# A change to a kernel

A Trainium2 kernel in Tile for eight cores. Each change is traced through the code before it is run; then its result is given, and at the end why.

## The inputs

From the reference program:

~~~python
kernel_name = 'mk_xattn_ffn_d2_seqx_r8_916309'
~~~

The reference program's inputs, by name, type and shape, before any split over the cores:

~~~text
x: bfloat16 [32, 64, 128]
ctx_1024: bfloat16 [32, 64, 128]
L0_xattn_Wq: bfloat16 [128, 128]
L0_xattn_bq: bfloat16 [128]
L0_xattn_Wk: bfloat16 [128, 128]
L0_xattn_bk: bfloat16 [128]
L0_xattn_Wv: bfloat16 [128, 128]
L0_xattn_bv: bfloat16 [128]
L0_xattn_Wo: bfloat16 [128, 128]
L0_xattn_bo: bfloat16 [128]
L0_ffn_w_gate: bfloat16 [128, 8]
L0_ffn_w_g: bfloat16 [8, 128, 176]
L0_ffn_w_u: bfloat16 [8, 128, 176]
L0_ffn_w_d: bfloat16 [8, 176, 128]
L1_xattn_Wq: bfloat16 [128, 128]
L1_xattn_bq: bfloat16 [128]
L1_xattn_Wk: bfloat16 [128, 128]
L1_xattn_bk: bfloat16 [128]
L1_xattn_Wv: bfloat16 [128, 128]
L1_xattn_bv: bfloat16 [128]
L1_xattn_Wo: bfloat16 [128, 128]
L1_xattn_bo: bfloat16 [128]
L1_ffn_gate_w: bfloat16 [128, 8]
L1_ffn_W1: bfloat16 [8, 128, 512]
L1_ffn_b1: bfloat16 [8, 512]
L1_ffn_W2: bfloat16 [8, 512, 128]
L1_ffn_b2: bfloat16 [8, 128]
~~~

## The kernel

This version passes the check below.

~~~python
import contextlib
import numpy as np
import concourse.bass as bass
from concourse import mybir
ACT = mybir.ActivationFunctionType
ALU = mybir.AluOpType
AX = mybir.AxisListType
BF = mybir.dt.bfloat16
F16 = mybir.dt.float16
F32 = mybir.dt.float32
U32 = mybir.dt.uint32
EPS = 1e-5
FILL = {1: 14, 4: 1, 25: 2, 153: 8, 154: 2, 158: 1, 167: 8, 211: 2, 222: 12, 229: 2, 238: 2, 340: 2, 352: 1, 366: 4, 367: 3, 376: 2}
PE_ORDER = (
    (1, 1), (0, 1), (2, 5), (8, 1), (7, 1), (11, 1), (9, 2), (12, 5), (151, 1), (113, 1), (25, 4), (17, 8), (29,
    8), (45, 8), (37, 8), (53, 8), (73, 12), (61, 12), (85, 28), (115, 8), (147, 4), (114, 1), (123, 24), (153,
    1), (152, 1), (154, 15), (173, 7), (169, 4), (180, 2), (191, 1), (182, 1), (200, 3), (183, 8), (192, 8),
    (207, 4), (203, 4), (212, 3), (211, 1), (215, 7), (226, 3), (222, 4), (236, 2), (330, 1), (238, 1), (229,
    7), (239, 12), (252, 8), (251, 1), (260, 31), (292, 1), (291, 1), (293, 1), (302, 12), (294, 8), (322, 8),
    (314, 8), (332, 8), (331, 1), (364, 1), (340, 24), (366, 6), (365, 1), (372, 9), (387, 4), (381, 2), (400,
    4), (412, 4), (383, 4), (425, 4), (391, 5), (442, 4), (396, 4), (408, 4), (421, 4), (438, 4), (404, 4),
    (454, 4), (416, 5), (466, 4), (434, 4), (450, 4), (478, 4), (429, 1), (462, 4), (474, 4), (430, 4), (486,
    4), (446, 4), (458, 4), (470, 4), (482, 4), (490, 12),
)
DVE_ORDER = (
    (4, 2), (1, 2), (0, 1), (3, 1), (6, 1), (8, 1), (7, 1), (9, 2), (14, 1), (11, 1), (15, 1), (12, 2), (17, 3),
    (16, 1), (20, 1), (22, 1), (21, 1), (23, 2), (26, 1), (25, 1), (28, 1), (27, 1), (29, 1), (31, 1), (30, 1),
    (32, 1), (36, 1), (33, 3), (37, 2), (41, 1), (40, 1), (39, 1), (44, 1), (42, 1), (45, 1), (43, 1), (48, 1),
    (47, 1), (46, 1), (50, 1), (53, 1), (49, 1), (56, 1), (52, 1), (51, 1), (58, 1), (55, 1), (60, 1), (54, 1),
    (57, 1), (62, 1), (59, 1), (61, 1), (64, 1), (63, 1), (66, 1), (65, 1), (67, 2), (70, 1), (69, 1), (71, 2),
    (74, 1), (76, 1), (73, 1), (77, 1), (79, 1), (75, 1), (78, 1), (81, 1), (80, 1), (82, 5), (88, 1), (91, 1),
    (93, 1), (87, 1), (96, 1), (89, 1), (98, 1), (90, 1), (92, 1), (100, 1), (102, 1), (94, 2), (97, 1), (99,
    1), (103, 1), (101, 1), (104, 5),
)
ACT_ORDER = (
    (0, 2), (4, 1), (2, 2), (5, 14), (24, 2), (22, 1), (19, 1), (23, 1), (20, 2), (26, 6), (37, 1), (32, 1),
    (38, 1), (33, 4), (39, 11), (53, 2), (50, 3), (56, 1), (55, 1), (57, 3), (61, 1), (64, 1), (60, 1), (62, 1),
    (66, 1), (68, 1), (63, 1), (65, 1), (67, 1), (69, 4),
)
POOL_ORDER = (
    (4, 1), (2, 1), (0, 1), (38, 1), (1, 1), (37, 1), (6, 1), (3, 1), (7, 1), (9, 1), (5, 1), (8, 1), (27, 1),
    (14, 1), (18, 1), (13, 1), (15, 2), (32, 3), (31, 1), (36, 1), (30, 1), (28, 2), (10, 1), (24, 2), (21, 1),
    (23, 1), (35, 1), (26, 1), (11, 1), (19, 1), (12, 1), (22, 1), (20, 1), (17, 1), (39, 1),
)
def input_shard_spec():
    eight = ("core_a", "core_b", "hbm")
    return {"x": (eight, None, None), "ctx_1024": (eight, None, None)}
def _consts():
    p = np.arange(128)
    mv = np.zeros((128, 2, 32), np.float16)
    for i in range(2):
        for c in range(32):
            mv[:, i, c] = (c // 8) == 2 * i + p // 64
    m8 = np.zeros((128, 8), np.float16)
    for j in range(8):
        m8[:, j] = (p // 8) % 8 == j
    return np.ascontiguousarray(np.concatenate([mv.reshape(128, 64), m8], axis=1))
def kernel(tc, ins, outs):
    nc = tc.nc
    mask_d = nc.inline_tensor(_consts(), name="masks")
    out = outs[0]
    NC0, NC1 = 11, 32
    RS8 = float(1.0 / np.sqrt(8.0))
    with contextlib.ExitStack() as es:
        cp = es.enter_context(tc.sbuf_pool(name="cp", bufs=1))
        cur = [0]
        class PerStream:
            def __init__(self, name, bufs):
                self.pools = [es.enter_context(tc.sbuf_pool(name=f"{name}{t}", bufs=bufs)) for t in range(2)]
            def tile(self, shape, dt, name):
                return self.pools[cur[0]].tile(shape, dt, name=f"{name}q{cur[0]}", tag=name)
        wk = PerStream("wk", 4)
        hp_ = PerStream("hp", 3)
        hq_ = PerStream("hq", 8)
        pres = es.enter_context(tc.psum_pool(name="pres", bufs=1))
        pools = [es.enter_context(tc.psum_pool(name=f"pst{t}", bufs=3)) for t in range(2)]
        npe = [0]
        fills, banks = {}, {}
        def fill(out):
            name = out.tensor.name
            bank, fresh = banks[name]
            banks[name] = (bank, False)
            fills[npe[0]] = [
                nc.tensor.matmul(bank, lhsT=wz[:, 0:128], rhs=wz[:, 0:bank.shape[1]], start=fresh, stop=True,
                                 skip_group_check=True).ins for _ in range(FILL.get(npe[0], 0))]
            npe[0] += 1
        def mm(out, **kw):
            fill(out)
            return nc.tensor.matmul(out, **kw)
        def tr(out, in_, ident_):
            fill(out)
            return nc.tensor.transpose(out, in_, ident_)
        def big(t, shape, dt, name):
            raw = pools[t].tile([128, 512], F32, name=f"{name}s{t}", tag=f"big{t}")
            banks[raw[:].tensor.name] = (raw[:, 0:256], True)
            n = int(np.prod(shape[1:]))
            v = raw[:, 0:n] if dt == F32 else raw[:].bitcast(dt)[:, 0:n]
            return v if len(shape) == 2 else v.rearrange("p (a b) -> p a b", a=shape[1])
        wz = cp.tile([128, 256], BF, name="wz")
        nc.vector.memset(wz[:], 0.0)
        epst = cp.tile([128, 1], F32, name="epst")
        nc.vector.memset(epst[:], EPS)
        x_sb = cp.tile([128, 2, 128], BF, name="x_sb")
        ctx_sb = cp.tile([128, 2, 128], BF, name="ctx_sb")
        c16 = cp.tile([128, 128], F16, name="c16t")
        msk = cp.tile([128, 72], F16, name="msk")
        wn = [cp.tile([128, 4, 128], BF, name=f"wn{l}") for l in range(2)]
        bro = [cp.tile([128, 4, 128], BF, name=f"bro{l}") for l in range(2)]
        for l in range(2):
            nc.vector.memset(bro[l][:], 0.0)
        ones = cp.tile([128, 256], BF, name="ones")
        nc.vector.memset(ones[:], 1.0)
        wgate = [cp.tile([128, 8], BF, name=f"wgate{l}") for l in range(2)]
        gbc = cp.tile([128, 8], BF, name="gbc")
        wg = cp.tile([128, 8, 176], BF, name="wg")
        wu = cp.tile([128, 8, 176], BF, name="wu")
        wd = cp.tile([128, NC0, 128], BF, name="wd")
        w1 = cp.tile([128, 8, 512], BF, name="w1")
        w1b = cp.tile([128, 8, 512], BF, name="w1b")
        w1e = cp.tile([128, 8, 512], BF, name="w1e")
        w2 = cp.tile([128, NC1, 128], BF, name="w2")
        b2s = cp.tile([128, 128], BF, name="b2s")
        nc.vector.memset(c16[:], 0.0)
        nc.gpsimd.affine_select(out=c16[:], in_=c16[:], pattern=[[-1, 128]], compare_op=ALU.not_equal, fill=1.0, base=0,
                                channel_multiplier=1)
        nc.gpsimd.memset(b2s[:], 0.0)
        mhalf = cp.tile([128, 1], F32, name="mhalf")
        nc.gpsimd.memset(mhalf[:], -0.5)
        tokview = lambda a: a.rearrange("b s d -> (b s) d").rearrange("(t p) d -> p t d", p=128)
        ld = nc.sync.dma_start
        def ld_w(l, i, n, q=ld):
            return q(out=wn[l][:, i, :], in_=ins[f"L{l}_xattn_{n}"][:, :])
        def ld_b(l, i, n, q=ld):
            return q(out=bro[l][0:1, i, :], in_=ins[f"L{l}_xattn_{n}"].rearrange("(o d) -> o d", o=1))
        ld(out=x_sb[:], in_=tokview(ins["x"]))
        ld(out=ctx_sb[:], in_=tokview(ins["ctx_1024"]))
        first = []
        nc.gpsimd.dma_start(out=msk[:], in_=mask_d[:, :])
        ld_w(0, 0, "Wk")
        ld_w(0, 1, "Wq")
        ld_b(0, 0, "bk")
        ld_b(0, 1, "bq")
        ld_w(0, 2, "Wv")
        ld_b(0, 2, "bv")
        ld_w(0, 3, "Wo")
        ld_b(0, 3, "bo")
        ld(out=wgate[0][:], in_=ins["L0_ffn_w_gate"][:, :])
        ld(out=wg[:], in_=ins["L0_ffn_w_g"].rearrange("e d m -> d e m"))
        for i, n in enumerate(("Wk", "Wq", "Wv", "Wo")):
            ld_w(1, i, n)
        ld(out=wu[:], in_=ins["L0_ffn_w_u"].rearrange("e d m -> d e m"))
        for i, n in enumerate(("bk", "bq", "bv", "bo")):
            ld_b(1, i, n)
        ld(out=wd[:], in_=ins["L0_ffn_w_d"].rearrange("e m d -> (e m) d").rearrange("(p c) d -> p c d", p=128))
        W1 = ins["L1_ffn_W1"]
        for q in range(2):
            ld(out=w1[:, 4 * q:4 * q + 4, :], in_=W1[4 * q:4 * q + 4].rearrange("e d f -> d e f"))
            ld(out=w1b[:, 4 * q:4 * q + 4, :],
               in_=W1[4 * q:4 * q + 4, 127:128, :].rearrange("e o f -> o e f").to_broadcast([128, 4, 512]))
        ld(out=w1e[127:128, :, :], in_=ins["L1_ffn_b1"].rearrange("(o e) f -> o e f", o=1))
        ld(out=wgate[1][:], in_=ins["L1_ffn_gate_w"][:, :])
        ld(out=gbc[:], in_=ins["L1_ffn_gate_w"][127:128, :].to_broadcast([128, 8]))
        ld(out=b2s[0:128:16, :], in_=ins["L1_ffn_b2"][:, :])
        ld(out=w2[:], in_=ins["L1_ffn_W2"].rearrange("e m d -> (e m) d").rearrange("(p c) d -> p c d", p=128))
        ident = c16[:]
        mv = msk[:, 0:64].rearrange("p (i c) -> p i c", i=2)
        m8 = cp.tile([128, 8, 64], F16, name="m8")
        nc.gpsimd.tensor_copy(out=m8[:], in_=msk[:, 64:72].unsqueeze(2).to_broadcast([128, 8, 64]))
        id32 = cp.tile([128, 128], F32, name="id32")
        nc.gpsimd.tensor_copy(out=id32[:], in_=ident)
        v4 = [cp.tile([128, 16, 2, 32], F16, name=f"v4_{l}") for l in range(2)]
        nc.gpsimd.memset(v4[0][:], 0.0)
        kb = [cp.tile([128, 4, 64], F16, name=f"kb{l}") for l in range(2)]
        k8 = [cp.tile([128, 4, 8, 64], F16, name=f"k8_{l}") for l in range(2)]
        wT = [cp.tile([128, 4, 128], BF, name=f"wT{l}") for l in range(2)]
        xres = [pres.tile([128, 512], F32, name=f"xres{t}") for t in range(2)]
        for t in range(2):
            banks[xres[t][:].tensor.name] = (xres[t][:, 0:128], True)
        def res(t):
            return xres[t][:, 0:128]
        def acc(t, lhsT, rhs, start=False):
            return mm(res(t), lhsT=lhsT, rhs=rhs, start=start, stop=True, skip_group_check=True)
        seen = {"x0": [], "s": [], "x1": [], "g": []}
        pre = {}
        def preload(ph, prev, name):
            with contextlib.ExitStack() as e2:
                for i in (seen[prev] if prev else first):
                    e2.enter_context(tc.issue_after(i.ins))
                pre[ph] = nc.scalar.preload_act_table_set(name)
        def act(ph, **kw):
            with tc.issue_after(pre[ph].ins):
                i = nc.scalar.activation(**kw)
            seen[ph].append(i)
        def layernorm(src, xn, ncol, mode):
            st = wk.tile([128, 6], F32, name="st")
            ag = wk.tile([128, 2], F32, name="ag")
            rstd = wk.tile([128, 1], F32, name="rstd")
            nc.vector.bn_stats(out=st[:], in_=src)
            yield
            nc.vector.bn_aggr(out=ag[:], in_=st[:])
            ve = wk.tile([128, 1], F32, name="ve")
            yield
            if mode != "P":
                act(mode, out=ve[:], in_=ag[:, 1:2], func=ACT.Ln, bias=epst[:])
                act(mode, out=rstd[:], in_=ve[:], func=ACT.Exp, scale=-0.5)
            else:
                nc.vector.tensor_scalar_add(out=ve[:], in0=ag[:, 1:2], scalar1=EPS)
                nc.gpsimd.tensor_tensor(out=rstd[:], in0=ve[:], in1=mhalf[:], op=ALU.pow)
            yield
            nc.vector.tensor_scalar(out=xn[:, 0:ncol], in0=src[:, 0:ncol], scalar1=ag[:, 0:1], scalar2=rstd[:],
                                    op0=ALU.subtract, op1=ALU.mult)
        def w_prep(l, t, a, eng):
            pw = big(t, [128, 2, 128], F32, "pw")
            for i in range(2):
                mm(pw[:, i, :], lhsT=wn[l][:, 2 * a + i, :], rhs=ident, start=True, stop=True)
            eng(out=wT[l][:, 2 * a:2 * a + 2, :], in_=pw[:])
        def k_prep(l, t):
            pk = big(t, [128, 256], F32, "pk")
            mm(pk[:], lhsT=bro[l][:, 0, :], rhs=ones[:], start=True, stop=False)
            mm(pk[:], lhsT=wT[l][:, 0, :], rhs=ctxT[:], start=False, stop=True)
            nc.scalar.copy(out=kb[l][:], in_=pk[:].rearrange("p (b k) -> p b k", b=4))
        def k_mask(l, t):
            if l == 0:
                nc.vector.tensor_tensor(out=k8[l][:, 2 * t:2 * t + 2, :, :],
                                        in0=kb[l][:, 2 * t:2 * t + 2, :].unsqueeze(2).to_broadcast([128, 2, 8, 64]),
                                        in1=m8[:].unsqueeze(1).to_broadcast([128, 2, 8, 64]), op=ALU.mult)
                return
            for b in (2 * t, 2 * t + 1):
                for j in (0, 4):
                    nc.gpsimd.tensor_tensor(out=k8[l][:, b, j:j + 4, :],
                                            in0=kb[l][:, b, :].unsqueeze(1).to_broadcast([128, 4, 64]),
                                            in1=m8[:, j:j + 4, :], op=ALU.mult)
        def v_prep(l, t, engs):
            pv = big(t, [128, 4, 128], F32, "pv")
            mm(pv[:], lhsT=ones[:, 0:128], rhs=bro[l][:, 2, :].unsqueeze(1).to_broadcast([128, 4, 128]),
                             start=True, stop=False, skip_group_check=True)
            for b in range(4):
                for u in range(2):
                    mm(pv[64 * u:64 * u + 64, b, :], lhsT=ctxT[:, 64 * b:64 * b + 64], rhs=wT[l][:, 2, :],
                                     start=False, stop=True, skip_group_check=True)
            for i in range(2):
                for u in range(2):
                    c = 8 * (2 * i + u)
                    eng = nc.scalar.copy if engs[2 * i + u] == "A" else nc.vector.tensor_copy
                    eng(out=v4[l][64 * u:64 * u + 64, :, i, c:c + 8],
                        in_=pv[64 * u:64 * u + 64].rearrange("p b (g c) -> p (b g) c", g=4)[:, :, c:c + 8])
        def attention(l, t, src, mode):
            xn = wk.tile([128, 128], F16, name="xn")
            yield from layernorm(src, xn, 128, mode)
            pt = big(t, [128, 128], F16, "pt")
            tr(pt[:], xn[:], ident)
            yield
            xnT = wk.tile([128, 128], F16, name="xnTa")
            nc.vector.tensor_copy(out=xnT[:], in_=pt[:])
            pq = big(t, [128, 128], F32, "pq")
            mm(pq[:], lhsT=bro[l][:, 1, :], rhs=ones[:, 0:128], start=True, stop=False)
            mm(pq[:], lhsT=wT[l][:, 1, :], rhs=xnT[:], start=False, stop=True)
            yield
            qT = wk.tile([128, 128], F16, name="qT")
            nc.vector.tensor_copy(out=qT[:], in_=pq[:])
            yield
            nm = wk.tile([128, 2, 8], F16, name="nm")
            p = wk.tile([128, 8, 128], F16, name="p")
            Ss = []
            for G in range(2):
                S = big(t, [128, 8, 64], F32, "S")
                Ss.append(S)
                for b2 in range(2):
                    mm(S[64 * b2:64 * b2 + 64, :, :],
                                     lhsT=qT[64 * G:64 * G + 64, 64 * b2:64 * b2 + 64],
                                     rhs=k8[l][64 * G:64 * G + 64, 2 * t + b2, :, :], start=True, stop=True)
            def scores_t(G):
                ST = big(t, [128, 4, 128], F32, "ST")
                first = True
                for i in range(4):
                    for b2 in range(2):
                        mm(ST[:, i, 64 * b2:64 * b2 + 64],
                                         lhsT=k8[l][64 * G:64 * G + 64, 2 * t + b2, 2 * i:2 * i + 2, :],
                                         rhs=qT[64 * G:64 * G + 64, 64 * b2:64 * b2 + 64], start=first, stop=False,
                                         skip_group_check=True)
                        first = False
                return ST
            def sub_max(G, ST):
                for i in range(4):
                    for u in range(2):
                        c = 2 * i + u
                        im = mm(ST[64 * u:64 * u + 64, i, :], lhsT=nm[:, G, c:c + 1].to_broadcast([128, 64]),
                                         rhs=ident, start=False, stop=True, skip_group_check=True)
                act(("x0", "x1")[l], out=p[:, 4 * G:4 * G + 4, :], in_=ST[:], func=ACT.Exp, scale=RS8)
            def pv(G, od):
                for g in (2 * G, 2 * G + 1):
                    for i in range(2):
                        h = 2 * g + i
                        mm(od[32 * g:32 * g + 32, 1, :], lhsT=mv[:, i, :], rhs=p[:, h, :], start=(i == 0),
                                         stop=(i == 1), skip_group_check=True)
                    for b2 in range(2):
                        for i in range(2):
                            h = 2 * g + i
                            io = mm(od[32 * g:32 * g + 32, 0, 64 * b2:64 * b2 + 64],
                                             lhsT=v4[l][:, 4 * (2 * t + b2) + g, i, :],
                                             rhs=p[:, h, 64 * b2:64 * b2 + 64], start=False, stop=(i == 1),
                                             skip_group_check=True)
                return io
            ST0 = scores_t(0)
            yield
            nc.vector.tensor_reduce(out=nm[:, 0, :], in_=Ss[0][:], axis=AX.X, op=ALU.max, negate=True)
            sub_max(0, ST0)
            ST1 = scores_t(1)
            yield
            nc.vector.tensor_reduce(out=nm[:, 1, :], in_=Ss[1][:], axis=AX.X, op=ALU.max, negate=True)
            sub_max(1, ST1)
            yield
            od = big(t, [128, 2, 128], F32, "od")
            pv(0, od)
            yield
            pv(1, od)
            lnd = wk.tile([128, 128], F32, name="lnd")
            rd = wk.tile([128, 128], F32, name="rd")
            act(("x0", "x1")[l], out=lnd[:], in_=od[:, 1, :], func=ACT.Ln)
            act(("x0", "x1")[l], out=rd[:], in_=lnd[:], func=ACT.Exp, scale=-1.0)
            yield
            oT = wk.tile([128, 128], F16, name="oT")
            nc.vector.tensor_tensor(out=oT[:], in0=od[:, 0, :], in1=rd[:], op=ALU.mult)
            acc(t, ones[:, 0:128], bro[l][:, 3, :])
            acc(t, oT[:], wT[l][:, 3, :])
            yield
        def top2(lg):
            mx = wk.tile([128, 8], F32, name="mx")
            nc.vector.max(out=mx[:], in_=lg[:])
            return mx
        def bias_mask(ph, lg, mx):
            nb = wk.tile([128, 1], F32, name="nb")
            nc.vector.tensor_scalar(out=nb[:], in0=mx[:, 0:1], scalar1=mx[:, 1:2], scalar2=-0.5, op0=ALU.add, op1=ALU.mult)
            th = wk.tile([128, 8], F32, name="th")
            act(ph, out=th[:], in_=lg[:], func=ACT.Tanh, bias=nb[:])
            hm = wk.tile([128, 8], F32, name="hm")
            nc.vector.tensor_scalar(out=hm[:], in0=lg[:], scalar1=mx[:, 1:2], scalar2=0.5, op0=ALU.is_ge, op1=ALU.mult)
            return th, hm
        def gates(t, th, hm):
            gr = wk.tile([128, 8, 16], F16, name="gr")
            nc.vector.scalar_tensor_tensor(out=gr[:], in0=th[:].unsqueeze(2).to_broadcast([128, 8, 16]), scalar=1.0,
                                           in1=hm[:].unsqueeze(2).to_broadcast([128, 8, 16]), op0=ALU.add, op1=ALU.mult)
            pg = big(t, [128, 128], F32, "pg")
            mm(pg[:], lhsT=gr[:], rhs=ident, start=True, stop=True)
            return pg
        def gate_copy(pg):
            G = wk.tile([128, 128], BF, name="G")
            nc.vector.tensor_copy(out=G[:], in_=pg[:])
            return G
        def bc(G, n):
            return G[:].unsqueeze(1).to_broadcast([128, n, 128])
        def ffn0(t, mode):
            xn = wk.tile([128, 128], F32, name="xn32")
            yield from layernorm(res(t), xn, 128, mode)
            pt = big(t, [128, 128], F32, "pt32")
            tr(pt[:], xn[:], id32[:])
            yield
            xnT = wk.tile([128, 128], F16, name="xnT")
            xnT32 = wk.tile([128, 128], F32, name="xnT32")
            nc.vector.tensor_copy(out=xnT[:], in_=pt[:])
            nc.scalar.copy(out=xnT32[:], in_=pt[:])
            wgv = wg[:].rearrange("p e m -> p (e m)").rearrange("p (q c) -> p c q", c=NC0)
            wuv = wu[:].rearrange("p e m -> p (e m)").rearrange("p (q c) -> p c q", c=NC0)
            GRP = ((0, 4), (4, 4), (8, 3))
            def up(wv, j, name):
                c0, n = GRP[j]
                ps = big(t, [128, 4, 128], F32, name)
                for c in range(n):
                    mm(ps[:, c, :], lhsT=wv[:, c0 + c, :], rhs=xnT[:], start=True, stop=True)
                return ps
            def silu(j, pg_):
                n = GRP[j][1]
                sl = hp_.tile([128, 4, 128], BF, name="s")
                act("s", out=sl[:, 0:n, :], in_=pg_[:, 0:n, :], func=ACT.Silu)
                return sl
            def mul_u(j, sl, pu_):
                n = GRP[j][1]
                su = hp_.tile([128, 4, 128], BF, name="su")
                nc.vector.tensor_mul(out=su[:, 0:n, :], in0=sl[:, 0:n, :], in1=pu_[:, 0:n, :])
                return su
            def down(j, su, G):
                c0, n = GRP[j]
                h = hp_.tile([128, 4, 128], BF, name="h")
                nc.vector.tensor_mul(out=h[:, 0:n, :], in0=su[:, 0:n, :], in1=bc(G, n))
                for c in range(n):
                    i_d = acc(t, h[:, c, :], wd[:, c0 + c, :])
                return i_d
            pg0 = up(wgv, 0, "pg_")
            yield
            lg = big(t, [128, 8], F32, "lg")
            mm(lg[:], lhsT=xnT32[:], rhs=wgf[0][:], start=True, stop=True)
            s0 = silu(0, pg0)
            pu0 = up(wuv, 0, "pu_")
            mx = top2(lg)
            yield
            th, hm = bias_mask("s", lg, mx)
            pg1 = up(wgv, 1, "pg_")
            s1 = silu(1, pg1)
            yield
            pgt = gates(t, th, hm)
            su0 = mul_u(0, s0, pu0)
            yield
            G = gate_copy(pgt)
            pu1 = up(wuv, 1, "pu_")
            pg2 = up(wgv, 2, "pg_")
            s2 = silu(2, pg2)
            yield
            down(0, su0, G)
            su1 = mul_u(1, s1, pu1)
            pu2 = up(wuv, 2, "pu_")
            yield
            down(1, su1, G)
            su2 = mul_u(2, s2, pu2)
            yield
            down(2, su2, G)
            yield
        def ffn1(t, mode):
            xn = wk.tile([128, 128], F16, name="xn1")
            nc.gpsimd.memset(xn[:, 127:128], 1.0)
            yield from layernorm(res(t), xn, 127, mode)
            pt = big(t, [128, 128], F16, "pt1")
            tr(pt[:], xn[:], ident)
            yield
            xnT = wk.tile([128, 128], F16, name="xnT1")
            nc.vector.tensor_copy(out=xnT[:], in_=pt[:])
            w1v = w1e[:].rearrange("p e m -> p (e m)").rearrange("p (q c) -> p c q", c=NC1)
            def up(j):
                pz = big(t, [128, 4, 128], F32, "pz")
                for c in range(4):
                    mm(pz[:, c, :], lhsT=w1v[:, 4 * j + c, :], rhs=xnT[:], start=True, stop=True)
                a = hq_.tile([128, 4, 128], BF, name="a")
                act("g", out=a[:], in_=pz[:], func=ACT.Gelu)
                return a
            def down(j, a, G):
                h = hq_.tile([128, 4, 128], BF, name="h1")
                nc.vector.tensor_mul(out=h[:], in0=a[:], in1=bc(G, 4))
                for c in range(4):
                    acc(t, h[:, c, :], w2[:, 4 * j + c, :])
            lg = big(t, [128, 8], F32, "lg")
            mm(lg[:], lhsT=xnT[:], rhs=wgf[1][:], start=True, stop=True)
            a = [up(0)]
            mx = top2(lg)
            yield
            th, hm = bias_mask("g", lg, mx)
            a.append(up(1))
            yield
            pgt = gates(t, th, hm)
            a.append(up(2))
            yield
            G = gate_copy(pgt)
            acc(t, G[:], b2s[:])
            for j in range(8):
                down(j, a[j], G)
                if j + 3 < 8:
                    a.append(up(j + 3))
                if j == 7:
                    nc.vector.tensor_copy(out=ys[t][:], in_=res(t))
                yield
        def run(g, n=1):
            cur[0] = int(g is B)
            for _ in range(n):
                next(g)
        ys = [cp.tile([128, 128], BF, name=f"y{t}") for t in range(2)]
        wgf = [cp.tile([128, 8], F32, name="wgf0"), cp.tile([128, 8], F16, name="wgf1")]
        ctxT = cp.tile([128, 256], BF, name="ctxT")
        def stream(t):
            yield from attention(0, t, x_sb[:, t, :], "x0")
            yield from ffn0(t, ("x0", "P")[t])
            yield from attention(1, t, res(t), ("P", "x1")[t])
            yield from ffn1(t, ("x1", "P")[t])
        ET = mybir.EngineType
        if True:
            preload("x0", None, "natural_log_exp_and_others")
            A, B = stream(0), stream(1)
            for t in range(2):
                acc(t, ident, x_sb[:, t, :], start=True)
            for _ in range(3):
                run(A)
            pc = big(0, [128, 2, 128], F32, "pc")
            for t in range(2):
                mm(pc[:, t, :], lhsT=ctx_sb[:, t, :], rhs=ident, start=True, stop=True)
            nc.scalar.copy(out=ctxT[:], in_=pc[:].rearrange("p t d -> p (t d)"))
            for _ in range(3):
                run(B)
            w_prep(0, 0, 0, nc.scalar.copy)
            k_prep(0, 0)
            run(A, 3)
            k_mask(0, 0)
            run(B, 3)
            k_mask(0, 1)
            w_prep(0, 1, 1, nc.scalar.copy)
            v_prep(0, 1, "AAAA")
            nc.gpsimd.tensor_copy(out=wgf[0][:], in_=wgate[0][:])
            nc.gpsimd.memset(v4[1][:], 0.0)
            for c in 'AAAABABABABABsAwBABApBABABABAkBA0BABA1BeABABABABABABABABABABABABABABgABABABABABABABABABABABABABBBB':
                if c == "A":
                    run(A)
                elif c == "B":
                    run(B)
                elif c == "s":
                    preload("s", "x0", "silu_and_others")
                elif c == "e":
                    preload("x1", "s", "natural_log_exp_and_others")
                elif c == "g":
                    preload("g", "x1", "gelu_and_others")
                elif c == "w":
                    w_prep(1, 0, 0, nc.scalar.copy)
                    w_prep(1, 0, 1, nc.scalar.copy)
                elif c == "k":
                    k_prep(1, 0)
                    v_prep(1, 0, "AAAA")
                elif c in "01":
                    k_mask(1, int(c))
                elif c == "p":
                    nc.gpsimd.tensor_sub(out=wgf[1][:], in0=wgate[1][:], in1=gbc[:])
                    for q in range(16):
                        sl = (slice(0, 127), q // 2, slice(256 * (q % 2), 256 * (q % 2) + 256))
                        nc.gpsimd.tensor_sub(out=w1e[sl], in0=w1[sl], in1=w1b[sl])
        NS = mybir.DependencyInfo(mybir.DependencyClass.NoSync, mybir.DependencyReason.DATA)
        filler = {i.name for v in fills.values() for i in v}
        for eng, runs in ((ET.PE, PE_ORDER), (ET.DVE, DVE_ORDER), (ET.Activation, ACT_ORDER), (ET.Pool, POOL_ORDER)):
            traced = [i for i in nc.cur_bb.bb.instructions if i.engine == eng and i.name not in filler]
            chain = []
            for f, n in runs:
                for k in range(f, f + n):
                    if eng == ET.PE:
                        chain += fills[k]
                    chain.append(traced[k])
            for before, after in zip(chain, chain[1:]):
                tc.add_manual_dep(after, before.name, NS, reason="issue order")
        ov = out.rearrange("b s d -> (b s) d").rearrange("(r t p o) d -> t p r (o d)", r=8, p=64, o=2)
        evs = [cp.tile([64, 8, 256], BF, name=f"every{t}") for t in range(2)]
        for t in range(2):
            with tc.collective(replica_groups=[list(range(8))], shared_outs=[evs[t][:]], sems=1) as cc:
                (recv,) = cc.sems
                cc.remote_dma_broadcast_einops(evs[t][:], ys[t][:], remote_sem=recv, repeat="R (p o) f -> S p R (o f)",
                                                sizes={"o": 2})
                cc.wait_inc(recv, 16, acquire=[evs[t][:]])
            nc.sync.dma_start(out=ov[t], in_=evs[t][:])
~~~

## The check

Each version is built for the chip and then run in the instruction-level simulator with its race detector on. The run must end, and the outputs must be finite and agree with the reference within bounds. A version can fail by a data race, a semaphore race, a deadlock, NaN or inf, wrong values, a read of memory that it has not written, or a refusal by the build. The simulator fills memory that was never written with NaN and refuses most reads of bytes that still belong to an earlier tile. Tile gives a tile its slot at its first write; tiles of one tag take their slots in the order in which the code first writes them, while other ready work may be reordered; a deadlock over slots is found when the kernel is built.

## Change 1, to the kernel above

~~~diff
--- before.py
+++ after.py
@@ -1,7 +1,15 @@
 import contextlib
+import functools
 import numpy as np
 import concourse.bass as bass
 from concourse import mybir
+from concourse.kernels.custom_comms.operand import DstId, remote_transfer
+from concourse.libnrt import (
+    TRN2_NUM_CORES_PER_NODE,
+    PhysicalAddress,
+    get_dma_mask_from_physical,
+    logical_to_physical_core_id,
+)
 ACT = mybir.ActivationFunctionType
 ALU = mybir.AluOpType
 AX = mybir.AxisListType
@@ -42,6 +50,13 @@
     (14, 1), (18, 1), (13, 1), (15, 2), (32, 3), (31, 1), (36, 1), (30, 1), (28, 2), (10, 1), (24, 2), (21, 1),
     (23, 1), (35, 1), (26, 1), (11, 1), (19, 1), (12, 1), (22, 1), (20, 1), (17, 1), (39, 1),
 )
+NODE = TRN2_NUM_CORES_PER_NODE
+@functools.cache
+def _routes(node):
+    phys = [logical_to_physical_core_id(lg, node, trn_type="TRN2") for lg in range(NODE)]
+    to0 = [get_dma_mask_from_physical(p, phys[lg - lg % 8]) for lg, p in enumerate(phys)]
+    return {p: (lg % 8, phys[lg - lg % 8], to0[lg], sum(m.bit_count() for m in to0[lg - lg % 8:lg - lg % 8 + 8]))
+            for lg, p in enumerate(phys)}
 def input_shard_spec():
     eight = ("core_a", "core_b", "hbm")
     return {"x": (eight, None, None), "ctx_1024": (eight, None, None)}
@@ -124,6 +139,11 @@
         nc.gpsimd.affine_select(out=c16[:], in_=c16[:], pattern=[[-1, 128]], compare_op=ALU.not_equal, fill=1.0, base=0,
                                 channel_multiplier=1)
         nc.gpsimd.memset(b2s[:], 0.0)
+        zer = cp.tile([128, 1024], BF, name="zer")
+        nc.gpsimd.memset(zer[:], 0.0)
+        evs = [nc.dram_tensor(f"every{t}", [8, 128, 128], BF) for t in range(2)]
+        for t in range(2):
+            nc.sync.dma_start(out=evs[t].rearrange("r (a c) d -> (r a) (c d)", a=16), in_=zer[:])
         mhalf = cp.tile([128, 1], F32, name="mhalf")
         nc.gpsimd.memset(mhalf[:], -0.5)
         tokview = lambda a: a.rearrange("b s d -> (b s) d").rearrange("(t p) d -> p t d", p=128)
@@ -528,12 +548,16 @@
                     chain.append(traced[k])
             for before, after in zip(chain, chain[1:]):
                 tc.add_manual_dep(after, before.name, NS, reason="issue order")
-        ov = out.rearrange("b s d -> (b s) d").rearrange("(r t p o) d -> t p r (o d)", r=8, p=64, o=2)
-        evs = [cp.tile([64, 8, 256], BF, name=f"every{t}") for t in range(2)]
-        for t in range(2):
-            with tc.collective(replica_groups=[list(range(8))], shared_outs=[evs[t][:]], sems=1) as cc:
-                (recv,) = cc.sems
-                cc.remote_dma_broadcast_einops(evs[t][:], ys[t][:], remote_sem=recv, repeat="R (p o) f -> S p R (o f)",
-                                                sizes={"o": 2})
-                cc.wait_inc(recv, 16, acquire=[evs[t][:]])
-            nc.sync.dma_start(out=ov[t], in_=evs[t][:])
+        with tc.collective(replica_groups=[list(range(8))], shared_outs=[e[:, :, :] for e in evs], sems=2) as cc:
+            for t in range(2):
+                recv = cc.sems[t]
+                for arm in tc.SwitchCoreId([ET.Pool], n=NODE if _routes(0) == _routes(1) else 4 * NODE):
+                    rank, to, engines, arrivals = _routes(arm.node_id_4 & 1)[arm.pa.phys]
+                    pa = PhysicalAddress.from_phys(to)
+                    cc.remote_dma_fused([remote_transfer(dst_ids=[DstId(rid=pa.rid, pnc=pa.pnc)], dma_engine_mask=engines,
+                                                         remote_sem=recv.sem, src=ys[t][:], dst=evs[t][rank, :, :])])
+                    if rank == 0:
+                        cc.wait_inc(recv, arrivals, acquire=[evs[t][:, :, :]])
+                nc.sync.dma_start(
+                    out=out.rearrange("b s d -> (b s) d").rearrange("(r t a c) d -> t r a (c d)", r=8, t=2, a=16)[t],
+                    in_=evs[t].rearrange("r (a c) d -> r a (c d)", a=16))
~~~

### Trace

1. Hunks in order.
 - Imports: `functools`, `DstId`, `remote_transfer`, core-id helpers. No memory.
 - `NODE` and `_routes(node)`: a host table of (rank, root's physical core, DMA engine mask to the root, total of mask bits over eight senders).
 - After `nc.gpsimd.memset(b2s[:], 0.0)`: new SBUF tile `zer` [128,1024] BF, a Pool memset of it, two DRAM tensors `every{t}` [8,128,128], and two SP DMAs `zer` -> `evs[t]`. `mhalf`'s memset and all later Pool work now follow one more Pool instruction.
 - The tail: two broadcast collectives into SBUF become one collective with two semaphores. Each core sends `ys[t]` to rank 0's `evs[t][rank]`, only rank 0 waits, and `evs[t]` goes to `out`.
 - Not in the diff: `PE_ORDER`, `DVE_ORDER`, `ACT_ORDER`, `POOL_ORDER`.

2. Shapes of the zero fill. `"r (a c) d -> (r a) (c d)", a=16` on [8,128,128] gives c=8, so [128,1024], which matches `zer`. Both ends are BF. SBUF grows by 2048 bytes per partition for `zer`, while the two old `evs` tiles of 8*256*2 = 4096 bytes each go away. Space closes.

3. Shapes of the store. Output rows are 8*2*16*8 = 2048, and `"(r t a c) d -> t r a (c d)"` puts row p = 8a+c of rank r, half t at (r, a, c). `evs[t][rank, p, :]` holds token t*128+p of that rank, because `tokview` is `"(t p) d -> p t d"`. The two sides agree.

4. Is the zero fill ordered before a peer's remote write on rank 0? `shared_outs=[e[:, :, :] for e in evs]` names both tensors to the collective, and its ready signal is what peers wait for. How that signal is emitted is not in the printed lines. On what is printed, the fill is an earlier access of a shared output. No fault is shown here.

5. Semaphore counts. Half t uses `cc.sems[t]`, so the two halves do not share one. `arrivals` sums `m.bit_count()` over the eight senders in the root's group. The Trainium skill's DMA page says each participating engine's last descriptor makes a +1 write to the semaphore; whether `remote_dma_fused` counts so under a mask is not printed. Ranks 1..7 skip the wait and store their zeros: the passing code gave every core the whole output, and which cores the check compares is not printed. This is a possible F, not a certain one.

6. The added Pool memset has neighbours in a positional list. The code builds
 `traced = [i for i in nc.cur_bb.bb.instructions if i.engine == eng and i.name not in filler]`
 and then `chain.append(traced[k])` for the k of `POOL_ORDER`. An inserted Pool instruction shifts every later index by one, and `POOL_ORDER` is unchanged. Question: does the permutation still respect the data dependencies?

7. Old numbering. Visible Pool work: affine_select, b2s memset, mhalf memset, `msk` DMA, `m8` copy, `id32` copy, `v4[0]` memset (7); `wgf[0]` copy and `v4[1]` memset (2); ffn0 B's pow (1); letter p, 1+16 (17); `k_mask(1, .)` 4+4 (8); attention(1,0)'s pow (1); ffn1's two `xn` memsets and B's pow (3). The sum is 39, but `POOL_ORDER` names 0..39, which is 40. One extra instruction therefore exists. Where? The order begins with 4. Without an extra at or before that place, 4 would be the `m8` copy, which reads `msk` from DMA 3, and 3 comes later in the list; the passing version would then be cyclic. So the extra lies before the `m8` copy (a second instruction of affine_select or of the DMA, or an earlier one). Then 4 is the `msk` DMA (or its last part), 5 is `m8`, 6 `id32`, 7 `v4[0]`, 8 `wgf[0]`, 9 `v4[1]`. The old order 4, 2, 0, 38, 1, 37, 6, 3, 7, 9, 5, 8 fits: the DMA first, `m8` at 5 well after it, and 37, 38 the dependency-free `xn` memsets of ffn1.

8. New numbering. `zer` comes after b2s and before `mhalf` and the `msk` DMA. So 5 is the `msk` DMA (its last instruction), 6 the `m8` copy, 7 `id32`, 8 `v4[0]`, and so on; the total is 41. If the extra belongs to the DMA, its parts are 4 and 5, and 6 is still `m8`.

9. First trips of the chain with new meanings: 4, 2, 0, 38, 1, 37, 6, 3, 7, 9, 5. Position 7 of the chain is 6, the `m8` copy; position 11 is 5, the `msk` DMA. The pairs from `zip(chain, chain[1:])` go to
 `tc.add_manual_dep(after, before.name, NS, reason="issue order")`,
 so the DMA must issue after `m8`. But
 `nc.gpsimd.tensor_copy(out=m8[:], in_=msk[:, 64:72]...)`
 reads what `nc.gpsimd.dma_start(out=msk[:], in_=mask_d[:, :])` writes. `m8` waits for the DMA and the DMA is placed behind `m8`: a cycle.

10. A second, independent cycle. New 37 is old 36, since `zer` precedes it. The last three old entries, 37..39, are ffn1's memsets and pow, so old 36 is either a `k_mask(1, .)` product or attention(1,0)'s pow. It is now sixth in the chain, ahead of `m8`. The product reads `m8[:, j:j + 4, :]`. The pow needs layer 0's result, which needs `k_mask(0, 0)`, which also reads `m8`. Either way it waits on an instruction chained behind it.

11. Can the cycle dissolve? The edges are NoSync on one engine, so they fix order in a single stream, and the memory page says GpSimd's queue is strict FIFO. Nothing behind a blocked head can start. `traced` is taken before the collective, so the tail's Pool instructions do not alter the indices. The unnamed index 40 only leaves the last pow unchained.

12. PE, DVE and ACT lists: the change adds no instruction on those engines before the chain, so their indices stand.

13. Weighing. The gather-to-root leaves a possible F on seven cores, and its semaphore arithmetic rests on unseen code. The cycle of steps 9 and 10 holds on every schedule and is met while the build orders instructions, ahead of any run. Forecast: a deadlock, from the memset of `zer` displacing `POOL_ORDER`.

Verdict before the run: it deadlocks (chance of passing: 4 in 100).

### Result

The version deadlocked.

~~~text
concourse.bass_interp.DeadlockException: Deadlock detected!
Core 0, ins I-157, InstMemset from kernel.py::143 deadlocked waiting for instruction I-195, InstTensorCopy from kernel.py::188 to start in instruction I-157
Core 0, ins I-158, InstDMACopy from kernel.py::146 deadlocked waiting for instruction I-157, InstMemset from kernel.py::143 to complete in instruction I-158
Core 0, ins I-159, InstDMACopy from kernel.py::146 deadlocked waiting for instruction I-157, InstMemset from kernel.py::143 to complete in instruction I-159
Core 0, ins I-164, InstDMACopy from kernel.py::158 deadlocked waiting for instruction I-302, InstTensorCopy from kernel.py::513 to start in instruction I-164
Core 0, ins I-195, InstTensorCopy from kernel.py::188 deadlocked waiting for instruction I-164, InstDMACopy from kernel.py::158 to complete in instruction I-195
Core 0, ins I-195, InstTensorCopy from kernel.py::188 deadlocked waiting for instruction I-733, InstTensorTensor from kernel.py::228 to start in instruction I-195
Core 0, ins I-197, InstTensorCopy from kernel.py::190 deadlocked waiting for instruction I-157, InstMemset from kernel.py::143 to start in instruction I-197
Core 0, ins I-200, InstMemset from kernel.py::192 deadlocked waiting for instruction I-164, InstDMACopy from kernel.py::158 to start in instruction I-200
Core 0, ins I-272, InstTensorTensor from kernel.py::244 deadlocked waiting for instruction I-195, InstTensorCopy from kernel.py::188 to complete in instruction I-272
Core 0, ins I-282, InstTensorCopy from kernel.py::280 deadlocked waiting for instruction I-342, InstTensorReduce from /o
~~~

## Trying a fix

Step 9 found it: I-195 (line 188) is the `m8` copy, which needs the `msk` DMA I-164 (line 158), while I-164 sits behind I-302, further down the chain. I-157 (line 143), the `zer` memset, is the inserted index 3; it must stay outside `traced`.

~~~diff
--- before.py
+++ after.py
@@ -140,9 +140,4 @@
                                 channel_multiplier=1)
         nc.gpsimd.memset(b2s[:], 0.0)
-        zer = cp.tile([128, 1024], BF, name="zer")
-        nc.gpsimd.memset(zer[:], 0.0)
-        evs = [nc.dram_tensor(f"every{t}", [8, 128, 128], BF) for t in range(2)]
-        for t in range(2):
-            nc.sync.dma_start(out=evs[t].rearrange("r (a c) d -> (r a) (c d)", a=16), in_=zer[:])
         mhalf = cp.tile([128, 1], F32, name="mhalf")
         nc.gpsimd.memset(mhalf[:], -0.5)
@@ -549,4 +544,9 @@
             for before, after in zip(chain, chain[1:]):
                 tc.add_manual_dep(after, before.name, NS, reason="issue order")
+        zer = cp.tile([128, 1024], BF, name="zer")
+        nc.gpsimd.memset(zer[:], 0.0)
+        evs = [nc.dram_tensor(f"every{t}", [8, 128, 128], BF) for t in range(2)]
+        for t in range(2):
+            nc.sync.dma_start(out=evs[t].rearrange("r (a c) d -> (r a) (c d)", a=16), in_=zer[:])
         with tc.collective(replica_groups=[list(range(8))], shared_outs=[e[:, :, :] for e in evs], sems=2) as cc:
             for t in range(2):
~~~

With the memset traced after the chain, `POOL_ORDER` again names the instructions of the passing kernel, and the memset carries no issue-order edge. The zero fill still precedes the collective, so its ready signal can cover it. Space is unchanged. Hidden until now are the arrival counts, the order of peers' writes after the fill, and whether zeros from ranks 1 to 7 satisfy the check; these keep the forecast short of certain. Chance of passing: 77 in 100.

The patched version passed the check.

The run confirms that the chain deadlock is gone; the patched version was not run on a chip. The patch cures the fault and adds no order. It gives up the early trace place of the zero fill. "it must stay outside `traced`" is too strong: renumbering `POOL_ORDER` around index 3 would also restore the chain. The moved fill and the unchanged tail passed together.

## Why change 1 failed

`chain.append(traced[k])` picks by position, so an issue order fits only the instruction list it was made for. In a single stream, a reader chained ahead of its own writer can never start. The rule comes from the code. Before the change the same table was safe because its leading 4 named the `msk` DMA, ahead of the `m8` copy at 5.

On a chip. The build stops while the instructions are being ordered, so no program exists and nothing reaches a chip.

The trace in hindsight. The forecast was right. Step 9 decided it; its chain positions 7 and 11 recount correctly, and step 10's cycle is also real, by its second branch: new 37 is the pow of line 228 and not a `k_mask(1, .)` product.

Steps 1 and 5 are false in "only rank 0 waits" and "Ranks 1..7 skip the wait": `cc.wait_inc` only declares a count, and the store after the join waits for the largest count over the arms, up to which the join pads the others.

Step 7's extra instruction was inferred, its place left open. Since `zer` sits at 3, the extra precedes `zer`, so step 8's alternative of a two-part DMA at 4 and 5 falls.

Steps 4 and 5 rested on unprinted code. The patched version has the same tail, so the feared wrong values and arrival count do not fail this check.

To carry over. When a change adds an instruction on an engine whose issue order is a table of positions, renumber the list, or trace the addition after the instructions have been collected, and test each reader against its writer in the resulting chain; here one Pool memset was enough to put the `msk` DMA behind its reader.
